# A change to a kernel

A Trainium2 kernel in Tile for eight cores. Each change is traced through the code before it is run; then its result is given, and at the end why.

## The inputs

From the reference program:

~~~python
kernel_name = 'mk_adj_resnorm_d4_adj_512_45ee3c'
~~~

The reference program's inputs, by name, type and shape, before any split over the cores:

~~~text
x: bfloat16 [2708, 512]
adj: bfloat16 [2708, 2708]
L0_gnn_W: bfloat16 [512, 512]
L0_gnn_b: bfloat16 [512]
L1_gnn_W: bfloat16 [512, 512]
L1_gnn_b: bfloat16 [512]
L2_gnn_W_stack: bfloat16 [2, 512, 1024]
L3_gnn_W: bfloat16 [8, 512, 64]
L3_gnn_b: bfloat16 [8, 64]
~~~

## The kernel

This version passes the check below.

~~~python
from concourse import bass, mybir
BF = mybir.dt.bfloat16
F32 = mybir.dt.float32
OP = mybir.AluOpType
ACT = mybir.ActivationFunctionType
AX = mybir.AxisListType
ET = mybir.EngineType
NN = 2708
D = 512
R8 = 8
Q = 113
QP = 114
QM = 112
NS = 7
NT = 3
NO = Q * NT
NP = NO * R8
GROUPS = [list(range(8))]
STARTS = [max(339 * r - 4, 0) for r in range(R8)]
ROWS = "R p f -> S p R f"
def input_shard_spec():
    return {}
def kernel(tc, ins, outs):
    nc = tc.nc
    x_d, a_d = ins["x"], ins["adj"]
    out = outs[0]
    pid = nc.sync.partition_id()
    start = nc.s_assert_within(pid * 339 - 4 + ((8 - pid) >> 3) * 4, 0, 2369)
    with (
        tc.sbuf_pool(name="sb", bufs=1) as sb,
        tc.psum_pool(name="ps", bufs=8) as ps,
        tc.manual_schedule(engines={ET.PE, ET.Pool}),
    ):
        uid = [0]
        def nm_(p):
            uid[0] += 1
            return "%s_%d" % (p, uid[0])
        def bank(shape, dt=F32):
            return ps.tile(shape, dt, tag="b", name=nm_("bk"))
        def S(shape, dt=BF, tag=None, name="t"):
            n = nm_(name)
            return sb.tile(shape, dt, tag=tag or n, name=n)
        def blk(b, n):
            return b[:, 0:n * QP].rearrange("p (a b) -> p a b", a=n)[:, :, 0:Q]
        w1n = S([128, 4, D], tag="bigC2")
        nc.scalar.dma_start(out=w1n[:], in_=ins["L1_gnn_W"][:, :].rearrange("(c p) o -> p c o", p=128))
        anat = [S([Q, NP], tag=tg) for tg in ("p0", "p1", "bigC0")]
        for rt in range(NT):
            nc.gpsimd.memset(anat[rt][:, 335:339], 0.0)
        xtail = S([128, D])
        nc.gpsimd.memset(xtail[:], 0.0)
        for rt in range(NT):
            nc.sync.dma_start(out=anat[rt][:, 339:NP], in_=a_d[bass.ds(start + Q * rt, Q), 335:NN])
            nc.sync.dma_start(out=anat[rt][:, 0:335], in_=a_d[bass.ds(start + Q * rt, Q), 0:335])
        xs = [S([128, NS, D], tag="bigA%d" % t) for t in range(NT)]
        xhi = x_d[335:NN, :].rearrange("(r t q) f -> t r q f", r=7, t=NT)
        xlo = x_d[0:NO, :].rearrange("(t q) f -> t q f", t=NT)
        for t in range(NT):
            nc.sync.dma_start(
                out=xs[t][16:128, :, :].rearrange("p s f -> p (s f)"),
                in_=xhi[t, :, 0:QM, :].rearrange("r (a s) f -> r a (s f)", a=16))
            nc.sync.dma_start(
                out=xs[t][0:16, :, :].rearrange("a s f -> a (s f)"),
                in_=xlo[t, 0:QM, :].rearrange("(a s) f -> a (s f)", a=16))
        for t in range(NT):
            nc.sync.dma_start(out=xtail[t * 8 + 1:t * 8 + 8, :], in_=xhi[t, :, QM, :])
            nc.sync.dma_start(out=xtail[t * 8:t * 8 + 1, :], in_=xlo[t, QM:Q, :])
        w0 = S([128, 4, D])
        nc.sync.dma_start(out=w0[:], in_=ins["L0_gnn_W"][:, :].rearrange("(c p) o -> p c o", p=128))
        xown = S([Q, NT, D])
        nc.sync.dma_start(
            out=xown[:], in_=x_d[bass.ds(start, NO), :].rearrange("(t q) f -> q t f", q=Q))
        b0, b1, b3 = S([Q, D]), S([Q, D]), S([Q, D])
        nc.sync.dma_start(out=b0[:], in_=ins["L0_gnn_b"][:].partition_broadcast(Q))
        wh = [S([128, 4, D]) for l in range(2)]
        wsl = S([64, 2, D])
        for l in range(2):
            src = ins["L2_gnn_W_stack"][l, :, :]
            nc.sync.dma_start(out=wh[l][:], in_=src[:, 0:D].rearrange("(c p) o -> p c o", p=128))
            nc.sync.dma_start(out=wsl[:, l, :], in_=src[bass.ds(pid * 64, 64), D:2 * D])
        w3 = S([128, 4, 8, 64])
        for h in range(8):
            nc.sync.dma_start(
                out=w3[:, :, h, :], in_=ins["L3_gnn_W"][h, :, :].rearrange("(c p) e -> p c e", p=128))
        nc.sync.dma_start(out=b1[:], in_=ins["L1_gnn_b"][:].partition_broadcast(Q))
        nc.sync.dma_start(
            out=b3[:], in_=ins["L3_gnn_b"][:, :].rearrange("h e -> (h e)").partition_broadcast(Q))
        nc.scalar.preload_act_table_set("natural_log_exp_and_others")
        ident = S([128, 128])
        nc.gpsimd.memset(ident[:], 1.0)
        nc.gpsimd.affine_select(
            out=ident[:], in_=ident[:], compare_op=OP.is_equal, fill=0.0, base=0,
            pattern=[[-1, 128]], channel_multiplier=1,
        )
        eps = S([128, 2], F32)
        nc.gpsimd.memset(eps[:, 0:1], 1e-5)
        nc.gpsimd.memset(eps[:, 1:2], 1e-8)
        atail = S([128, NT, Q])
        nc.gpsimd.memset(atail[:], 0.0)
        ptl = S([128, NT, Q])
        nc.gpsimd.memset(ptl[:], 0.0)
        tails = [S([128, D]) for _ in range(4)]
        for tl in tails:
            nc.gpsimd.memset(tl[:], 0.0)
        def wT(dst, src):
            for c in range(4):
                b = bank([128, 1024], BF)
                for o in range(4):
                    nc.tensor.transpose(b[:, o * 128:(o + 1) * 128], src[:, o, c * 128:(c + 1) * 128], ident[:])
                nc.scalar.copy(dst[:, c, :], b[:, 0:512])
        w1T = S([128, 4, D])
        wT(w1T, w1n)
        at = [S([128, NS, NT, Q]) for t in range(NT)]
        deg, degm, dinv, rsum, dis, dg = (S([Q, NT], F32) for _ in range(6))
        rpart = S([Q, NT, 4], F32)
        for rt in range(NT):
            av = anat[rt][:].rearrange("p (r t q) -> p t r q", r=R8, t=NT)
            ap = S([Q, NT, NS, R8, 16], tag="pT%d" % rt)
            apt = S([Q, NT, R8], tag="apt%d" % rt)
            for t in range(NT):
                src = av[:, t, :, 0:QM].rearrange("p r (a s) -> p r a s", a=16)
                dst = ap[:, t, :, :, :].rearrange("p s r a -> p r a s")
                if t == 1:
                    nc.vector.tensor_scalar(
                        out=dst, in0=src, scalar1=1.0, scalar2=None, op0=OP.mult, op1=OP.add,
                        accum_out=rpart[:, rt, t:t + 1])
                else:
                    nc.scalar.activation(
                        out=dst, in_=src, func=ACT.Copy, accum_out=rpart[:, rt, t:t + 1])
            nc.vector.tensor_scalar(
                out=apt[:], in0=av[:, :, :, QM], scalar1=1.0, scalar2=None, op0=OP.mult, op1=OP.add,
                accum_out=rpart[:, rt, 3:4])
            for t in range(NT):
                b = bank([128, 1024], BF)
                for s in range(NS):
                    nc.tensor.transpose(
                        b[:, s * QP:s * QP + Q], ap[:, t, s, :, :].rearrange("p r a -> p (r a)"), ident[:Q, :Q])
                if t == 2:
                    nc.tensor.transpose(
                        b[:24, NS * QP:NS * QP + Q], apt[:].rearrange("p t r -> p (t r)"), ident[:Q, :Q])
                    nc.vector.tensor_copy(atail[:24, rt, :], b[:24, NS * QP:NS * QP + Q])
                    nc.vector.tensor_copy(at[t][:, :, rt, :], blk(b, NS))
                elif t == 1:
                    nc.scalar.copy(at[t][:, :, rt, :], blk(b, NS))
                else:
                    nc.vector.tensor_copy(at[t][:, :, rt, :], blk(b, NS))
        diag = S([Q, NT, Q])
        junks = S([Q, 4, NP], tag="gt")
        for rt in range(NT):
            c = slice(rt, rt + 1)
            nc.vector.tensor_scalar(
                out=junks[:, rt, :], in0=anat[rt][:], scalar1=0.0, scalar2=None,
                op0=OP.not_equal, op1=OP.add, accum_out=deg[:, c])
            nc.vector.tensor_scalar(out=degm[:, c], in0=deg[:, c], scalar1=1.0, scalar2=None, op0=OP.max)
            nc.vector.tensor_scalar(out=dg[:, c], in0=degm[:, c], scalar1=1.0, scalar2=None, op0=OP.add)
            nc.vector.tensor_scalar(
                out=diag[:, rt, :], in0=ident[:Q, :Q], scalar1=dg[:, c], scalar2=None, op0=OP.mult)
            nc.vector.reciprocal(dinv[:, c], degm[:, c])
            nc.vector.tensor_reduce(out=rsum[:, c], in_=rpart[:, rt, :], axis=AX.X, op=OP.add)
        nc.scalar.activation(out=dis[:], in_=rsum[:], func=ACT.Ln, bias=eps[:Q, 1:2])
        nc.scalar.activation(out=dis[:], in_=dis[:], func=ACT.Exp, scale=-0.5)
        def agg(acc, rt, xk, xtl, ak, atl, t, s0=0, s1=NS, first=False, last=False):
            if t == NT:
                s0, s1 = 0, 1
            for s in range(s0, s1):
                for f in range(4):
                    fs = slice(f * 128, (f + 1) * 128)
                    lhsT = xk[t][:, s, fs] if t < NT else xtl[:, fs]
                    rhs = ak[t][:, s, rt, :] if t < NT else atl[:, rt, :]
                    nc.tensor.matmul(
                        acc[:, f * Q:(f + 1) * Q], lhsT=lhsT, rhs=rhs,
                        start=(first and s == 0 and f == 0), stop=(last and f == 3),
                        skip_group_check=True)
        def evac(acc, rt):
            g = S([128, 4, Q], tag="aggT%d" % rt)
            av = acc[:, 0:4 * Q].rearrange("p (a b) -> p a b", a=4)
            nc.vector.tensor_copy(g[:, 0:2, :], av[:, 0:2, :])
            nc.scalar.copy(g[:, 2:4, :], av[:, 2:4, :])
            return g
        def proj(g, w):
            p = bank([Q, 512])
            for f in range(4):
                nc.tensor.matmul(p[:], lhsT=g[:, f, :], rhs=w[:, f, :], start=(f == 0), stop=(f == 3))
            return p
        st = S([Q, NT, 6], F32)
        mv = S([Q, NT, 2], F32)
        rs = S([Q, NT], F32)
        def ln_stats(y, rt):
            nc.vector.bn_stats(out=st[:, rt, :], in_=y)
            nc.vector.bn_aggr(out=mv[:, rt, :], in_=st[:, rt, :])
            nc.scalar.activation(out=rs[:, rt:rt + 1], in_=mv[:, rt, 1:2], func=ACT.Ln, bias=eps[:Q, 0:1])
            nc.scalar.activation(out=rs[:, rt:rt + 1], in_=rs[:, rt:rt + 1], func=ACT.Exp, scale=-0.5)
        def norm(o, y, rt, sc=None, eng=None):
            (eng or nc.vector).tensor_scalar(
                out=o, in0=y, scalar1=mv[:, rt, 0:1],
                scalar2=(rs[:, rt:rt + 1] if sc is None else sc),
                op0=OP.subtract, op1=OP.mult)
        def ytile(rt):
            return S([Q, D], F32, tag="y%d" % rt)
        def res(which):
            return [S([Q, D], F32, tag="%s%d" % (which, rt)) for rt in range(NT)]
        def big(which):
            return [S([128, NS, D], tag="big%s%d" % (which, t)) for t in range(NT)]
        def bigT():
            return S([128, NT, R8, 4, Q], tag="gt")
        def xrow(rt):
            return S([Q, D], tag="xr%d" % rt)
        def make_xT(xr, rt):
            b = bank([128, 1024], BF)
            for f in range(4):
                nc.tensor.transpose(b[:, f * QP:f * QP + Q], xr[:, f * 128:(f + 1) * 128], ident[:Q, :Q])
            o = S([128, 4, Q], tag="xTo%d" % rt)
            nc.scalar.copy(o[:], blk(b, 4))
            return o
        def send_rows(cc, g, tl, xr, rt, sem):
            n = cc.remote_dma_broadcast_einops(
                g[rt][:], xr[0:QM, :], remote_sem=sem, repeat="R (a s) f -> S (R a) s f", sizes=dict(a=16))
            n += cc.remote_dma_broadcast_einops(
                tl[rt * 8:(rt + 1) * 8, :], xr[QM:Q, :], remote_sem=sem, repeat="R p f -> S (R p) f")
            return n
        def share_row(cc, g, tl, xr, rt, sem):
            n = send_rows(cc, g, tl, xr, rt, sem)
            cc.wait_inc(sem, n, acquire=[g[rt][:], tl[rt * 8:(rt + 1) * 8, :]])
        def send_T(cc, gT, xT, rt, sem):
            return cc.remote_dma_broadcast_einops(
                gT[:, rt, :, :, :].rearrange("p r f q -> p r (f q)"), xT[:].rearrange("p f q -> p (f q)"),
                remote_sem=sem, repeat=ROWS)
        a0 = (xs, xtail, at, atail)
        accs = {}
        def fin0(rt):
            agg(accs[rt], rt, *a0, NT)
            for f in range(4):
                nc.tensor.matmul(
                    accs[rt][:, f * Q:(f + 1) * Q], lhsT=xown[:, rt, f * 128:(f + 1) * 128],
                    rhs=diag[:, rt, :], start=False, stop=(f == 3), skip_group_check=True)
            return evac(accs[rt], rt)
        g1 = big("B")
        x1 = res("ra")
        sc1 = S([Q, NT], F32)
        mfull = S([128, 2, 4, R8, 64])
        cm = tc.collective(replica_groups=GROUPS, shared_outs=[g[:] for g in g1] + [tails[0][:], mfull[:]], sems=4)
        cc = cm.__enter__()
        inc = []
        ys = []
        def post0(rt, p):
            y = ytile(rt)
            ys.append(y)
            nc.vector.scalar_tensor_tensor(
                out=y[:], in0=p[:], scalar=dinv[:, rt:rt + 1], in1=b0[:], op0=OP.mult, op1=OP.add)
            nc.vector.scalar_tensor_tensor(
                out=y[:], in0=y[:], scalar=0.0, in1=xown[:, rt, :], op0=OP.max, op1=OP.add)
            ln_stats(y[:], rt)
            nc.vector.tensor_tensor(out=sc1[:, rt:rt + 1], in0=rs[:, rt:rt + 1], in1=dis[:, rt:rt + 1], op=OP.mult)
            xr = xrow(rt)
            norm(xr[:], y[:], rt, sc1[:, rt:rt + 1])
            share_row(cc, g1, tails[0], xr, rt, cc.sems[rt])
        for rt in range(2):
            accs[rt] = bank([128, 512])
            agg(accs[rt], rt, *a0, 0, first=True)
        agg(accs[0], 0, *a0, 1)
        agg(accs[0], 0, *a0, 2)
        e0 = fin0(0)
        agg(accs[1], 1, *a0, 1, 0, 4)
        post0(0, proj(e0, w0))
        agg(accs[1], 1, *a0, 1, 4, NS)
        agg(accs[1], 1, *a0, 2)
        e1 = fin0(1)
        accs[2] = bank([128, 512])
        agg(accs[2], 2, *a0, 0, 0, 4, first=True)
        post0(1, proj(e1, w0))
        agg(accs[2], 2, *a0, 0, 4, NS)
        agg(accs[2], 2, *a0, 1)
        agg(accs[2], 2, *a0, 2)
        e2 = fin0(2)
        stg = [S([128, 4, D], tag="bigC%d" % l) for l in range(2)]
        msl = S([128, 2, 4, 64])
        wT(stg[0], wh[0])
        post0(2, proj(e2, w0))
        wT(stg[1], wh[1])
        for l in range(2):
            b = bank([128, 1024], BF)
            for e in range(4):
                nc.tensor.transpose(b[:, e * 64:(e + 1) * 64], wsl[:, l, e * 128:(e + 1) * 128], ident[:64, :64])
            wsT = S([128, 4, 64])
            nc.scalar.copy(wsT[:].rearrange("p a b -> p (a b)"), b[:, 0:256])
            b = bank([128, 512])
            for f in range(4):
                for e in range(4):
                    nc.tensor.matmul(
                        b[:, f * 64:(f + 1) * 64], lhsT=stg[l][:, e, f * 128:(f + 1) * 128], rhs=wsT[:, e, :],
                        start=(f == 0 and e == 0), stop=(f == 3 and e == 3), skip_group_check=True)
            nc.scalar.copy(msl[:, l, :, :].rearrange("p a b -> p (a b)"), b[:, 0:256])
        incm = cc.remote_dma_broadcast_einops(
            mfull[:].rearrange("p l f r o -> p (l f) r o"), msl[:].rearrange("p l f o -> p (l f) o"),
            remote_sem=cc.sems[3], repeat="R p b o -> S p b R o")
        cc.wait_inc(cc.sems[3], incm, acquire=[mfull[:]])
        cm.__exit__(None, None, None)
        for rt in range(NT):
            norm(x1[rt][:], ys[rt][:], rt, eng=nc.gpsimd)
            nc.gpsimd.tensor_tensor(out=x1[rt][:], in0=x1[rt][:], in1=b1[:], op=OP.add)
        def conv(args, w, post, mid=None):
            acc = [bank([128, 512]) for _ in range(NT)]
            for rt in range(NT):
                agg(acc[rt], rt, *args, 0, first=True)
            agg(acc[0], 0, *args, 1)
            agg(acc[1], 1, *args, 1)
            agg(acc[0], 0, *args, 2)
            agg(acc[0], 0, *args, NT, last=True)
            e = evac(acc[0], 0)
            agg(acc[1], 1, *args, 2, 0, 4)
            post(0, proj(e, w))
            agg(acc[1], 1, *args, 2, 4, NS)
            agg(acc[1], 1, *args, NT, last=True)
            e = evac(acc[1], 1)
            agg(acc[2], 2, *args, 1, 0, 4)
            post(1, proj(e, w))
            agg(acc[2], 2, *args, 1, 4, NS)
            if mid:
                mid(0)
            agg(acc[2], 2, *args, 2)
            agg(acc[2], 2, *args, NT, last=True)
            e = evac(acc[2], 2)
            if mid:
                mid(1)
            post(2, proj(e, w))
        def qproj(l, xT, rt):
            q = S([128, 4, Q], tag="qT%d" % rt)
            b = bank([128, 512])
            for o in range(4):
                for f in range(4):
                    nc.tensor.matmul(
                        b[:, o * Q:(o + 1) * Q],
                        lhsT=mfull[:, l, f, 2 * o:2 * o + 2, :].rearrange("p r o -> p (r o)"), rhs=xT[:, f, :],
                        start=(f == 0 and o == 0), stop=(f == 3 and o == 3), skip_group_check=True)
            nc.scalar.copy(q[:].rearrange("p a b -> p (a b)"), b[:, 0:4 * Q])
            return q
        g2, g2T = big("C"), bigT()
        x2 = res("rb")
        xTo, qT, xrs, ys, inc, incT = {}, {}, {}, {}, [], []
        cm = tc.collective(
            replica_groups=GROUPS, shared_outs=[g[:] for g in g2] + [g2T[:]] + [tails[1][:]], sems=2 * NT)
        cc = cm.__enter__()
        def post1(rt, p):
            y = ys[rt] = ytile(rt)
            nc.vector.scalar_tensor_tensor(
                out=y[:], in0=p[:], scalar=dis[:, rt:rt + 1], in1=x1[rt][:], op0=OP.mult, op1=OP.add)
            ln_stats(y[:], rt)
            xrs[rt] = xrow(rt)
            norm(xrs[rt][:], y[:], rt)
        def share_T(rt):
            xTo[rt] = make_xT(xrs[rt], rt)
            n = send_T(cc, gT_next, xTo[rt], rt, cc.sems[rt])
            cc.wait_inc(cc.sems[rt], n, acquire=[gT_next[:, rt, :, :, :]])
        def share_rows(g, tl):
            for rt in range(NT):
                share_row(cc, g, tl, xrs[rt], rt, cc.sems[NT + rt])
        gT_next = g2T
        conv((g1, tails[0], at, atail), w1T, post1, mid=lambda i: share_T(i) if i == 0 else None)
        qT[0] = qproj(0, xTo[0], 0)
        share_T(1)
        qT[1] = qproj(0, xTo[1], 1)
        share_T(2)
        qT[2] = qproj(0, xTo[2], 2)
        share_rows(g2, tails[1])
        cm.__exit__(None, None, None)
        for rt in range(NT):
            norm(x2[rt][:], ys[rt][:], rt, eng=nc.gpsimd)
        def gat(g, tl, gT, qT, w, p2tag, post, late=None, m0=None, m1=None):
            pT = [S([128, NS, NT, Q], tag="pT%d" % t) for t in range(NT)]
            rinv = S([Q, NT], F32)
            nb = [S([Q, 10], F32, tag="nb%d" % rt) for rt in range(NT)]
            s6 = [S([Q, NT, 2], F32, tag="s6_%d" % rt) for rt in range(NT)]
            sw = [S([Q, NT, 2], F32, tag="sw_%d" % rt) for rt in range(NT)]
            cf = [S([Q, NT], F32, tag="cf%d" % rt) for rt in range(NT)]
            ps_ = [S([Q, NP], tag=tg) for tg in ("p0", "p1", p2tag)]
            def scores(rt, t):
                bs = []
                for h in range(2):
                    b = bank([Q, 512])
                    n = 4 - h
                    last = t == NT - 1 and h == 1
                    for f in range(4):
                        rhs = gT[:, t, :, f, 0:QM].rearrange("p r (a s) -> p s r a", a=16)[:, 4 * h:4 * h + n]
                        nc.tensor.matmul(
                            b[:, 0:128 * n].rearrange("p (s r a) -> p s r a", s=n, a=16), lhsT=qT[rt][:, f, :],
                            rhs=rhs, start=(f == 0), stop=(f == 3 and not last), skip_group_check=True)
                    if last:
                        for f in range(4):
                            nc.tensor.matmul(
                                b[:, 384:408].rearrange("p (t r) -> p t r", t=NT), lhsT=qT[rt][:, f, :],
                                rhs=gT[:, :, :, f, QM], start=False, stop=(f == 3), skip_group_check=True)
                        nc.vector.memset(b[:, 15:272:128], -1e30)
                        nc.vector.memset(b[:, 400:401], -1e30)
                    w_ = (408 if last else 384) if h else 512
                    k = 3 * t + 1 + h
                    nc.vector.tensor_reduce(
                        out=nb[rt][:, k:k + 1], in_=b[:, 0:w_], axis=AX.X, op=OP.max, negate=True)
                    bs.append((b, w_))
                lo = 3 * t if t else 1
                nm = nb[rt][:, 3 * t + 3:3 * t + 4]
                nc.vector.tensor_reduce(out=nm, in_=nb[rt][:, lo:3 * t + 3], axis=AX.X, op=OP.min)
                for h in range(2):
                    b, w_ = bs[h]
                    c0 = 896 * t + 512 * h
                    nc.scalar.activation(
                        out=ps_[rt][:, c0:c0 + w_], in_=b[:, 0:w_], func=ACT.Exp,
                        bias=nm, accum_out=s6[rt][:, t, h:h + 1])
                if t == NT - 1:
                    nc.scalar.activation(
                        out=cf[rt][:], in_=nb[rt][:, 3:10:3], func=ACT.Exp, scale=-1.0, bias=nm)
                    for u in range(NT - 1):
                        pv = ps_[rt][:, 896 * u:896 * u + 896]
                        nc.vector.tensor_scalar(
                            out=pv, in0=pv, scalar1=cf[rt][:, u:u + 1], scalar2=None, op0=OP.mult)
                    nc.vector.tensor_tensor(
                        out=sw[rt][:], in0=s6[rt][:], in1=cf[rt][:].unsqueeze(2).to_broadcast([Q, NT, 2]), op=OP.mult)
                    nc.vector.tensor_reduce(out=rinv[:, rt:rt + 1], in_=sw[rt][:], axis=AX.XY, op=OP.add)
                    nc.vector.reciprocal(rinv[:, rt:rt + 1], rinv[:, rt:rt + 1])
            def ptrans(rt):
                p = ps_[rt]
                for t in range(NT):
                    b = bank([128, 1024], BF)
                    for s in range(NS):
                        nc.tensor.transpose(
                            b[:, s * QP:s * QP + Q], p[:, 896 * t + 128 * s:896 * t + 128 * s + 128], ident[:Q, :Q])
                    if t == NT - 1:
                        nc.tensor.transpose(b[:24, NS * QP:NS * QP + Q], p[:, 2688:2712], ident[:Q, :Q])
                    nc.vector.tensor_tensor(
                        out=pT[t][:, :, rt, :], in0=blk(b, NS), in1=at[t][:, :, rt, :], op=OP.mult)
                    if t == NT - 1:
                        nc.vector.tensor_tensor(
                            out=ptl[:24, rt, :], in0=b[:24, NS * QP:NS * QP + Q], in1=atail[:24, rt, :], op=OP.mult)
            args = (g, tl, pT, ptl)
            scores(0, 0)
            scores(1, 0)
            if late:
                late()
            scores(2, 0)
            scores(0, 1)
            scores(1, 1)
            scores(0, 2)
            scores(1, 2)
            scores(2, 1)
            ptrans(0)
            scores(2, 2)
            ptrans(1)
            acc = bank([128, 512])
            for t in range(NT):
                agg(acc, 0, *args, t, first=(t == 0))
            agg(acc, 0, *args, NT, last=True)
            e = evac(acc, 0)
            ptrans(2)
            post(0, proj(e, w), rinv)
            acc = bank([128, 512])
            for t in range(NT):
                agg(acc, 1, *args, t, first=(t == 0))
            if m0:
                m0()
            agg(acc, 1, *args, NT, last=True)
            e = evac(acc, 1)
            acc = bank([128, 512])
            agg(acc, 2, *args, 0, first=True)
            post(1, proj(e, w), rinv)
            agg(acc, 2, *args, 1)
            agg(acc, 2, *args, 2)
            agg(acc, 2, *args, NT, last=True)
            e = evac(acc, 2)
            if m1:
                m1()
            post(2, proj(e, w), rinv)
        g3 = big("A")
        z1 = res("ra")
        qT2 = {}
        cm = [None]
        def post2(rt, p, rinv):
            y = ytile(rt)
            nc.vector.scalar_tensor_tensor(
                out=y[:], in0=p[:], scalar=rinv[:, rt:rt + 1], in1=x2[rt][:], op0=OP.mult, op1=OP.add)
            xrs[rt] = xrow(rt)
            nc.vector.scalar_tensor_tensor(
                out=xrs[rt][:], in0=y[:], scalar=0.01, in1=y[:], op0=OP.mult, op1=OP.max)
            ys[rt] = y
        def m0():
            nonlocal cc, gT_next
            gT_next = bigT()
            cm[0] = tc.collective(
                replica_groups=GROUPS, shared_outs=[g[:] for g in g3] + [gT_next[:]] + [tails[2][:]], sems=2 * NT)
            cc = cm[0].__enter__()
            share_T(0)
            qT2[0] = qproj(1, xTo[0], 0)
        def m1():
            share_T(1)
            qT2[1] = qproj(1, xTo[1], 1)
        gat(g2, tails[1], g2T, qT, wh[0], "bigB0", post2, m0=m0, m1=m1)
        def late():
            share_T(2)
            qT2[2] = qproj(1, xTo[2], 2)
            share_rows(g3, tails[2])
            cm[0].__exit__(None, None, None)
            for rt in range(NT):
                nc.vector.scalar_tensor_tensor(
                    out=z1[rt][:], in0=ys[rt][:], scalar=0.01, in1=ys[rt][:], op0=OP.mult, op1=OP.max)
        x3 = res("ra")
        inc3 = []
        ys3 = {}
        state = {}
        def post3(rt, p, rinv):
            if rt == 0:
                state["g4"] = big("B")
                state["cm"] = tc.collective(
                    replica_groups=GROUPS, shared_outs=[g[:] for g in state["g4"]] + [tails[3][:]], sems=NT)
                state["cc"] = state["cm"].__enter__()
            c, g4 = state["cc"], state["g4"]
            y = ys3[rt] = ytile(rt)
            nc.vector.scalar_tensor_tensor(
                out=y[:], in0=p[:], scalar=rinv[:, rt:rt + 1], in1=z1[rt][:], op0=OP.mult, op1=OP.add)
            nc.vector.scalar_tensor_tensor(
                out=y[:], in0=y[:], scalar=0.01, in1=y[:], op0=OP.mult, op1=OP.max)
            nc.vector.tensor_tensor(out=y[:], in0=y[:], in1=x2[rt][:], op=OP.add)
            ln_stats(y[:], rt)
            xr = xrow(rt)
            norm(xr[:], y[:], rt)
            share_row(c, g4, tails[3], xr, rt, c.sems[rt])
        gat(g3, tails[2], gT_next, qT2, wh[1], "bigC0", post3, late=late)
        state["cm"].__exit__(None, None, None)
        for rt in range(NT):
            norm(x3[rt][:], ys3[rt][:], rt, eng=nc.gpsimd)
            nc.gpsimd.tensor_tensor(out=x3[rt][:], in0=x3[rt][:], in1=b3[:], op=OP.add)
        g5 = [S([Q, R8, D], tag="bigC%d" % t) for t in range(NT)]
        cm5 = tc.collective(replica_groups=GROUPS, shared_outs=[g[:] for g in g5], sems=NT)
        cc = cm5.__enter__()
        def post4(rt, p):
            y = ytile(rt)
            nc.vector.tensor_tensor(out=y[:], in0=p[:], in1=x3[rt][:], op=OP.add)
            ln_stats(y[:], rt)
            xr = xrow(rt)
            norm(xr[:], y[:], rt)
            n = cc.remote_dma_broadcast_einops(g5[rt][:], xr[:], remote_sem=cc.sems[rt], repeat=ROWS)
            cc.wait_inc(cc.sems[rt], n, acquire=[g5[rt][:]])
        conv((state["g4"], tails[3], at, atail), w3[:].rearrange("p c h e -> p c (h e)"), post4)
        cm5.__exit__(None, None, None)
        for t in range(NT):
            k = Q - 4 if t == NT - 1 else Q
            nc.scalar.dma_start(out=out[Q * t:Q * t + k, :], in_=g5[t][:k, 0, :])
            nc.sync.dma_start(
                out=out[335:NN, :].rearrange("(r t q) f -> t q r f", r=7, t=NT)[t, :, :, :],
                in_=g5[t][:, 1:R8, :])
~~~

## The check

Each version is built for the chip and then run in the instruction-level simulator with its race detector on. The run must end, and the outputs must be finite and agree with the reference within bounds. A version can fail by a data race, a semaphore race, a deadlock, NaN or inf, wrong values, a read of memory that it has not written, or a refusal by the build. The simulator fills memory that was never written with NaN and refuses most reads of bytes that still belong to an earlier tile. Tile gives a tile its slot at its first write; tiles of one tag take their slots in the order in which the code first writes them, while other ready work may be reordered; a deadlock over slots is found when the kernel is built.

## Change 1, to the kernel above

~~~diff
--- before.py
+++ after.py
@@ -1,4 +1,5 @@
 from concourse import bass, mybir
+from concourse.replica_groups import get_cc_xor_peer_info
 BF = mybir.dt.bfloat16
 F32 = mybir.dt.float32
 OP = mybir.AluOpType
@@ -533,15 +534,29 @@
             y = ytile(rt)
             nc.vector.tensor_tensor(out=y[:], in0=p[:], in1=x3[rt][:], op=OP.add)
             ln_stats(y[:], rt)
-            xr = xrow(rt)
-            norm(xr[:], y[:], rt)
-            n = cc.remote_dma_broadcast_einops(g5[rt][:], xr[:], remote_sem=cc.sems[rt], repeat=ROWS)
-            cc.wait_inc(cc.sems[rt], n, acquire=[g5[rt][:]])
+            xrs[rt] = xrow(rt)
+            norm(xrs[rt][:], y[:], rt)
         conv((state["g4"], tails[3], at, atail), w3[:].rearrange("p c h e -> p c (h e)"), post4)
-        cm5.__exit__(None, None, None)
         for t in range(NT):
             k = Q - 4 if t == NT - 1 else Q
-            nc.scalar.dma_start(out=out[Q * t:Q * t + k, :], in_=g5[t][:k, 0, :])
-            nc.sync.dma_start(
-                out=out[335:NN, :].rearrange("(r t q) f -> t q r f", r=7, t=NT)[t, :, :, :],
-                in_=g5[t][:, 1:R8, :])
+            nc.scalar.dma_start(out=out[Q * t:Q * t + k, :], in_=xrs[t][:k, :])
+        for arm in tc.SwitchCoreId([ET.Pool, ET.SP]):
+            lg = arm.logical
+            if lg % 8:
+                to = get_cc_xor_peer_info(lg, lg % 8, node_id_4=arm.node_id_4)
+                for t in range(NT):
+                    cc.remote_dma(
+                        g5[t][:, lg % 8, :], xrs[t][:], remote_sem=cc.sems[t], pid=to.peer_pid,
+                        routing_id=to.peer_routing_id, dma_engine_mask=to.peer_dma_mask)
+            else:
+                n = sum(
+                    bin(get_cc_xor_peer_info(lg + r, r, node_id_4=arm.node_id_4).peer_dma_mask).count("1")
+                    for r in range(1, R8))
+                cc.wait_entry_barrier(synchronizes=[g[:] for g in g5])
+                for t in range(NT):
+                    cc.wait_inc(cc.sems[t], n, acquire=[g5[t][:]])
+                for t in range(NT):
+                    nc.sync.dma_start(
+                        out=out[335:NN, :].rearrange("(r t q) f -> t q r f", r=7, t=NT)[t, :, :, :],
+                        in_=g5[t][:, 1:R8, :])
+        cm5.__exit__(None, None, None)
~~~

### Trace

1. The diff, hunk by hunk.
 - The import adds `get_cc_xor_peer_info`, which is builder code whose body is not printed.
 - `post4` keeps the normalised rows in `xrs[rt]` (tags `xr0` to `xr2`, [113, 512] bf16) and drops the broadcast into `g5[rt]` together with its `wait_inc`.
 - `cm5.__exit__` moves from just after `conv` to the end.
 - The scalar-queue store of `out[0:335]` now reads `xrs[t][:k, :]` in place of `g5[t][:k, 0, :]`, on every core.
 - A `tc.SwitchCoreId([ET.Pool, ET.SP])` holds two kinds of arm. Non-zero cores send into `g5[t][:, lg % 8, :]` with `cc.sems[t]`. Core zero waits for the entry barrier and for n, then stores `out[335:NN]`.

2. Names and tile lifetimes. Could `xrs[rt]` be an older tile? It was last set in `post2`, but `xrs[rt] = xrow(rt)` in `post4` rebinds it for rt = 0, 1 and 2 before the loops that read it. `norm(xrs[rt][:], y[:], rt)` then writes all 113 rows and 512 columns. In between, `post3` used a local `xr` of the same tag, so the slot order is `post2`, `post3`, `post4`. No later `xrow` call exists, so the tile of `post4` is not displaced while the store and the remote sends read it. Within one tag with `bufs=1`, the first write of `post4` must follow the release of the `post3` tile, which `share_row` read. The code has that same order before the change.

3. Shapes and coverage of the output on core 0. `start` is max(339·0−4, 0) = 0, so core 0 owns rows 0 to 338.
 - t = 0 stores `out[0:113]` and t = 1 stores `out[113:226]`.
 - t = 2 has k = 109 and stores `out[226:335]`.
 - Core r starts at 339r−4, so core 1 starts at 335 and core 7 at 2369. `out[335:NN]` has 2373 rows = 7·3·113, and slot r of `g5[t]` maps to block r−1.
 - Core 7 ends at 2369 + 339 = 2708.

 Every row of core 0's output is therefore written once. The removed use of slot 0 leaves `g5[t][:, 0, :]` unwritten, and the remaining read, `in_=g5[t][:, 1:R8, :]`, does not touch it.

4. Destination and source of a send. For lg = 1 the XOR distance is 1 and the peer is 1^1 = 0. For lg = 4 it is 4^4 = 0, and for lg = 7 it is 7^7 = 0. All senders thus aim at core 0, each at its own slot: 1, 4 and 7 in these trips. Two senders never write the same bytes of `g5`. The source is `xrs[t][:]`, [113, 512] bf16. The destination is [113, 512], a slice whose partition is still dim 0. Shapes agree, and both operands are in SBUF.

5. Semaphore counts. Does n match what arrives? On core 0 the sum runs over r = 1 to 7 with `get_cc_xor_peer_info(lg + r, r, node_id_4=arm.node_id_4)`. The sender of id lg + r calls the same function with its own `lg` and `lg % 8` = r. The masks counted are the ones sent as `dma_engine_mask=to.peer_dma_mask`. Each of the three semaphores receives one DMA from each of seven senders, so each should rise by the sum of the seven popcounts, if each engine in the mask posts one increment. The Trainium skill's DMA page says each participating engine's last descriptor posts a strongly ordered +1, landing after that engine's data. A wait for the total is then met only when all shares have landed. The body of `remote_dma` is not printed, so its increment per engine cannot be confirmed here.

6. Could a shorter set of arrivals meet the wait? The wait is for the full sum per t, and nothing else increments `cc.sems[t]` in `cm5`, since the old broadcast is gone. Several DMAs share one semaphore, yet only one wait, for their total, is placed on it. Partial arrivals therefore release nothing.

7. May a sender write core 0's `g5` while core 0 still uses those bytes? `g5` takes tags `bigC0` to `bigC2`. `bigC0` last held `ps_[2]` of the second `gat`, read in `ptrans`; the other two last held `g2`. In core 0's arm `cc.wait_entry_barrier(synchronizes=[g[:] for g in g5])` names all three tiles before the waits. The senders carry no such call, but neither did the earlier `remote_dma_broadcast_einops` calls, where the protection came with the collective's `shared_outs`. `cm5` still declares `shared_outs=[g[:] for g in g5]`. Whether `remote_dma` places the sender's half of the barrier in each arm is builder code and is left out.

8. Order on core 0 between landing and store. `cc.wait_inc(cc.sems[t], n, acquire=[g5[t][:]])` stands before the `nc.sync.dma_start` that reads `g5[t]`, and the acquire makes that tile a tracked write. SP is among the switch's engines, so the store is legal in the arm.

9. Is a circular wait possible? The senders need their own `xrs` and readiness from core 0. Core 0 needs the arrivals, but it gives readiness once its `bigC` tiles are released, which depends on the second `gat` and not on the sends of `cm5`. The switch stands after `conv`, so no PE or Pool work of `conv` waits on it. The scalar stores lie outside it and need only `xrs`. No cycle appears.

10. Races on `out`. The scalar queue writes rows 0 to 334 and SP writes 335 onward, so the ranges are disjoint and need no order. On core 0 the send arm is not taken, so its `xrs` is only read by its own store.

11. Other cores' output. Core 3 writes its own rows into `out[0:335]` and writes nothing at 335 onward. If the check compared each core's tensor, core 3 would hold wrong rows and unwritten ones. The printed text does not say which core's output is compared. The code's split into one gathering core is coherent only if core 0's tensor is the result, and that copy is complete by step 3.

12. Weighing. No certain fault was followed to a failure in the printed lines. The riskiest new access is the remote write into `g5` on core 0, closed as far as printed by the `shared_outs` of `cm5` and by `wait_inc` with n. Two doubts remain: the comparison of the other cores' outputs, which would give wrong values or NaN, and the sender's half of the barrier. The forecast is a pass, held with moderate confidence.

Verdict before the run: it passes the check (chance of passing: 62 in 100).

### Result

The version passed the check.

## Why change 1 passed

A near version read memory that it had not written, or went out of bounds:

~~~text
concourse.bass_interp.WorkerFailure: Worker process crashed during simulation: 3 (exit code 1), 5 (exit code 1), 7 (exit code 1)
Worker 3 raised RuntimeError: Attempt to read data for sbuf tensor t_282_2568 (id: 172) accessed memory that's potentially conflicting with
- t_101_842 (line 43, id: 75)
- t_232_1928 (line 43, id: 157)
~~~

From that version to this one:

~~~diff
--- before.py
+++ after.py
@@ -541,5 +541,5 @@
             k = Q - 4 if t == NT - 1 else Q
             nc.scalar.dma_start(out=out[Q * t:Q * t + k, :], in_=xrs[t][:k, :])
-        for arm in tc.SwitchCoreId([ET.Pool]):
+        for arm in tc.SwitchCoreId([ET.Pool, ET.SP]):
             lg = arm.logical
             if lg % 8:
@@ -556,7 +556,7 @@
                 for t in range(NT):
                     cc.wait_inc(cc.sems[t], n, acquire=[g5[t][:]])
+                for t in range(NT):
+                    nc.sync.dma_start(
+                        out=out[335:NN, :].rearrange("(r t q) f -> t q r f", r=7, t=NT)[t, :, :, :],
+                        in_=g5[t][:, 1:R8, :])
         cm5.__exit__(None, None, None)
-        for t in range(NT):
-            nc.sync.dma_start(
-                out=out[335:NN, :].rearrange("(r t q) f -> t q r f", r=7, t=NT)[t, :, :, :],
-                in_=g5[t][:, 1:R8, :])
~~~

The easiest place to break was the big store, `in_=g5[t][:, 1:R8, :]`. Every send goes to the peer at `lg ^ (lg % 8)`, so only core 0's `g5` is filled. On the other seven cores nothing writes `g5`, whose tags `bigC0` to `bigC2` earlier held other tiles.

The near version stored after `cm5.__exit__`, outside the switch, so every core read `g5`. Workers 3, 5 and 7 stopped: tensor `t_282_2568` still conflicted with `t_101_842` and `t_232_1928`. The first number in each name is the count that `nm_` gives; counted through the code, 282 is `g5[0]`, 101 is `g2[0]` and 232 is `ps_[2]` of the second `gat`, all of tag `bigC0`. A wait after the join for the largest count gives those cores no bytes.

The passing version puts the store in the `else` arm and adds `ET.SP` to the switch, so only core 0 reads. There `wait_inc` executes nothing itself, but its `acquire=[g5[t][:]]` makes the store of `g5[t]` wait for the count `n`. Slots 1 to 7 each have one sender, and slot 0 is not read. The deciding rule, that most reads of bytes still belonging to an earlier tile are refused, comes from the check and the message.

On a chip. No chip run of this version is shown, and a pass in the simulator leaves that open.

The trace in hindsight. The forecast was right. Steps 4 and 8 carry it: all sends aim at core 0, and its store follows the acquire inside the arm. The trace never joined them into the real risk, that `g5` stays unfilled on seven cores and must not be read there; step 3 asked only about slot 0. Steps 5 and 7 rested on the unprinted body of `remote_dma`; the pass settles in the simulator that `n` matched and that no race over the sender's entry was reported. Step 11's doubt is settled too: the unwritten rows of the other cores' `out` did not fail the check.

To carry over. When a broadcast to all cores becomes a gather to one, check that every read of the receive buffer moves into that core's arm, with the reading engine listed in the switch.
